# A change to a kernel

A Trainium2 kernel in Tile for eight cores. Each change is traced through the code before it is run; then its result is given, and at the end why.

## The reference

~~~python
import numpy as np
import jax
import jax.numpy as jnp
def _softmax(x, axis=-1):
    return jax.nn.softmax(x, axis=axis)
def _gelu(x):
    return jax.nn.gelu(x, approximate=True)
def _silu(x):
    return jax.nn.silu(x)
def _sigmoid(x):
    return jax.nn.sigmoid(x)
def _layernorm(x, axis=-1, eps=1e-05):
    m = jnp.mean(x, axis=axis, keepdims=True)
    v = jnp.var(x, axis=axis, keepdims=True)
    return (x - m) / jnp.sqrt(v + eps)
def _scatter_add(tgt, idx, src, axis=0):
    return tgt.at[idx].add(src)
def _segment_sum(src, seg, n):
    return jax.ops.segment_sum(src, seg, n)
kernel_name = 'mk_macaron_d1_jaxref_r8_64c3c9'
def setup_float32(seed: int=0):
    np.random.seed(seed)
    _w = jnp.asarray
    def _L0_attn_setup():
        import jax, jax.numpy as jnp
        import numpy as np
        import math
        DIM = 128
        HEADS = 16
        DIM_K = DIM // HEADS
        SEQ = 256
        def _rope_tables(seq_len, dim):
            pos = jnp.arange(seq_len, dtype=jnp.float32)[:, None]
            freqs = jnp.exp(jnp.arange(0, dim, 2, dtype=jnp.float32) * (-math.log(10000.0) / dim))
            ang = pos * freqs
            return (jnp.cos(ang), jnp.sin(ang))
        def _apply_rope(x, cos, sin):
            even = x[..., ::2]
            odd = x[..., 1::2]
            return jnp.concatenate([even * cos - odd * sin, even * sin + odd * cos], axis=-1)
        key = jax.random.key(0)
        ks = jax.random.split(key, 6)
        B, S, D = (2, SEQ, DIM)
        scale = 1.0 / math.sqrt(D)
        return {'x': jax.random.normal(ks[0], (B, S, D), dtype=jnp.float32), 'wq': jax.random.normal(ks[1], (D, D), dtype=jnp.float32) * scale, 'wk': jax.random.normal(ks[2], (D, D), dtype=jnp.float32) * scale, 'wv': jax.random.normal(ks[3], (D, D), dtype=jnp.float32) * scale, 'wo_w': jax.random.normal(ks[4], (D, D), dtype=jnp.float32) * scale, 'wo_b': jax.random.normal(ks[5], (D,), dtype=jnp.float32) * 0.01}
    _L0_attn_in = _L0_attn_setup()
    def _L0_ffn_setup():
        import jax, jax.numpy as jnp
        import numpy as np
        E = 16
        K = 4
        B, S, H, I = (4, 128, 128, 256)
        key = jax.random.key(0)
        k0, k1, k2, k3 = jax.random.split(key, 4)
        scale = 0.02
        return {'hidden_states': jax.random.normal(k0, (B, S, H), jnp.float32), 'router_w': jax.random.normal(k1, (H, E), jnp.float32) * scale, 'router_b': jnp.zeros((E,), jnp.float32), 'w1': jax.random.normal(k2, (E, H, I), jnp.float32) * scale, 'b1': jnp.zeros((E, I), jnp.float32), 'w2': jax.random.normal(k3, (E, I, H), jnp.float32) * scale, 'b2': jnp.zeros((E, H), jnp.float32)}
    _L0_ffn_in = _L0_ffn_setup()
    _d = {'L0_attn_x': _L0_attn_in['x'], 'L0_attn_wq': _L0_attn_in['wq'], 'L0_attn_wk': _L0_attn_in['wk'], 'L0_attn_wv': _L0_attn_in['wv'], 'L0_attn_wo_w': _L0_attn_in['wo_w'], 'L0_attn_wo_b': _L0_attn_in['wo_b'], 'L0_ffn_router_w': _L0_ffn_in['router_w'], 'L0_ffn_router_b': _L0_ffn_in['router_b'], 'L0_ffn_w1': _L0_ffn_in['w1'], 'L0_ffn_b1': _L0_ffn_in['b1'], 'L0_ffn_w2': _L0_ffn_in['w2'], 'L0_ffn_b2': _L0_ffn_in['b2']}
    _x0 = _d['L0_attn_x']
    _d['L0_attn_x'] = jax.random.normal(jax.random.fold_in(jax.random.key(0), 1), (1, 2048, 128), dtype=_x0.dtype)
    del _x0
    return _d
def reference_float32(L0_attn_x, L0_attn_wq, L0_attn_wk, L0_attn_wv, L0_attn_wo_w, L0_attn_wo_b, L0_ffn_router_w, L0_ffn_router_b, L0_ffn_w1, L0_ffn_b1, L0_ffn_w2, L0_ffn_b2):
    def _L0_attn_ref(x, wq, wk, wv, wo_w, wo_b):
        import jax, jax.numpy as jnp
        import numpy as np
        import math
        DIM = 128
        HEADS = 16
        DIM_K = DIM // HEADS
        SEQ = 256
        def _rope_tables(seq_len, dim):
            pos = jnp.arange(seq_len, dtype=jnp.float32)[:, None]
            freqs = jnp.exp(jnp.arange(0, dim, 2, dtype=jnp.float32) * (-math.log(10000.0) / dim))
            ang = pos * freqs
            return (jnp.cos(ang), jnp.sin(ang))
        def _apply_rope(x, cos, sin):
            even = x[..., ::2]
            odd = x[..., 1::2]
            return jnp.concatenate([even * cos - odd * sin, even * sin + odd * cos], axis=-1)
        B, S, D = x.shape
        cos, sin = _rope_tables(S, D)
        Q = _apply_rope(jnp.einsum('bsd,ed->bse', x, wq), cos, sin)
        K = _apply_rope(jnp.einsum('bsd,ed->bse', x, wk), cos, sin)
        V = jnp.einsum('bsd,ed->bse', x, wv)
        Q = Q.reshape(B, S, HEADS, DIM_K).transpose(0, 2, 1, 3)
        K = K.reshape(B, S, HEADS, DIM_K).transpose(0, 2, 1, 3)
        V = V.reshape(B, S, HEADS, DIM_K).transpose(0, 2, 1, 3)
        scores = jnp.einsum('bhqd,bhkd->bhqk', Q, K) / math.sqrt(DIM_K)
        weights = jax.nn.softmax(scores, axis=-1)
        out = jnp.einsum('bhqk,bhkd->bhqd', weights, V)
        out = out.transpose(0, 2, 1, 3).reshape(B, S, D)
        return jnp.einsum('bsd,ed->bse', out, wo_w) + wo_b
    def _L0_ffn_ref(hidden_states, router_w, router_b, w1, b1, w2, b2):
        import jax, jax.numpy as jnp
        import numpy as np
        E = 16
        K = 4
        B, S, H, I = (4, 128, 128, 256)
        b, s, h = hidden_states.shape
        logits = hidden_states @ router_w + router_b
        probs = jax.nn.softmax(logits, axis=-1)
        topw, topi = jax.lax.top_k(probs, K)
        topw = topw / jnp.sum(topw, axis=-1, keepdims=True)
        combine = jnp.sum(jax.nn.one_hot(topi, E, dtype=hidden_states.dtype) * topw[..., None], axis=2)
        x = hidden_states.reshape(b * s, h)
        c = combine.reshape(b * s, E)
        def body(acc, expert):
            w1e, b1e, w2e, b2e, ce = expert
            hmid = jax.nn.gelu(x @ w1e + b1e, approximate=False)
            return (acc + (hmid @ w2e + b2e) * ce[:, None], None)
        out, _ = jax.lax.scan(body, jnp.zeros_like(x), (w1, b1, w2, b2, c.T))
        return out.reshape(b, s, h)
    x = L0_attn_x
    x = x + 0.5 * _L0_ffn_ref(_layernorm(x, axis=-1), L0_ffn_router_w, L0_ffn_router_b, L0_ffn_w1, L0_ffn_b1, L0_ffn_w2, L0_ffn_b2)
    x = x + _L0_attn_ref(_layernorm(x, axis=-1), L0_attn_wq, L0_attn_wk, L0_attn_wv, L0_attn_wo_w, L0_attn_wo_b)
    x = x + 0.5 * _L0_ffn_ref(_layernorm(x, axis=-1), L0_ffn_router_w, L0_ffn_router_b, L0_ffn_w1, L0_ffn_b1, L0_ffn_w2, L0_ffn_b2)
    return x
_drawn_inputs = setup_float32
def setup_float32(seed=0):
    import zlib
    import numpy as np
    out = dict(_drawn_inputs(seed))
    spreads = {'L0_ffn_router_b': (0.0, 0.1), 'L0_ffn_b1': (0.0, 0.8), 'L0_ffn_b2': (0.0, 0.1)}
    factors = {'L0_attn_wo_b': 4.698, 'L0_ffn_w1': 2.998, 'L0_ffn_w2': 2.694}
    for name, (base, spread) in spreads.items():
        noise = np.random.default_rng([zlib.crc32(name.encode()), seed]).standard_normal(out[name].shape)
        drawn = base * np.exp(spread * noise) if base else spread * noise
        out[name] = jnp.asarray(drawn.astype(out[name].dtype))
    for name, factor in factors.items():
        out[name] = (out[name] * factor).astype(out[name].dtype)
    return out
def setup_inputs():
    return {k: jnp.asarray(v).astype(jnp.bfloat16) for k, v in setup_float32(0).items()}
def reference(**inputs):
    out = reference_float32(**{k: v.astype(jnp.float32) for k, v in inputs.items()})
    return jax.tree.map(lambda v: v.astype(jnp.bfloat16), out)
~~~

## The kernel

This version passes the check below.

~~~python
import math
import numpy as np
import concourse.bass as bass
from concourse import mybir
BF = mybir.dt.bfloat16
F32 = mybir.dt.float32
U32 = mybir.dt.uint32
ALU = mybir.AluOpType
ACTF = mybir.ActivationFunctionType
AX = mybir.AxisListType
E, I, H = 16, 256, 128
NH, DK = 16, 8
KC = 128 + NH * 9
LIMIT = 70.0
GROUPS = [list(range(8))]
def input_shard_spec():
    return {"L0_attn_x": (None, ("core_a", "core_b", "hbm"), None)}
def _rope_table():
    pos = np.arange(2048, dtype=np.float32)[:, None]
    freqs = np.exp(np.arange(0, 128, 2, dtype=np.float32) * (-math.log(10000.0) / 128)).astype(np.float32)
    ang = (pos * freqs).astype(np.float32)
    cos, sin = np.cos(ang), np.sin(ang)
    out = np.zeros((8, 128, 2, 256), np.float32)
    for r in range(8):
        for t in range(2):
            rows = r * 256 + 2 * np.arange(128) + t
            for half in range(2):
                out[r, half * 64:(half + 1) * 64, 0, t * 128:(t + 1) * 128] = cos[rows].T
                out[r, half * 64:(half + 1) * 64, 1, t * 128:(t + 1) * 128] = sin[rows].T
    return out.reshape(8, 128, 512)
def _consts():
    ident = np.eye(128, dtype=np.float32)
    mask = np.zeros((128, 4), np.float32)
    mask[np.arange(128), (np.arange(128) // 8) % 4] = 1.0
    iota = np.tile(np.arange(16, dtype=np.uint32), (128, 4)).view(np.float32)
    return np.concatenate([ident, mask, iota], axis=1)
def kernel(tc, ins, outs):
    nc = tc.nc
    ET = mybir.EngineType
    x_in = ins["L0_attn_x"]
    rope_dram = nc.inline_tensor(_rope_table(), name="rope_tab")
    const_dram = nc.inline_tensor(_consts(), name="const_tab")
    from contextlib import ExitStack
    with ExitStack() as ctx:
        P = ctx.enter_context(tc.sbuf_pool(name="persist", bufs=1))
        W = ctx.enter_context(tc.sbuf_pool(name="work", bufs=2))
        HB = ctx.enter_context(tc.sbuf_pool(name="hid", bufs=6))
        JB = ctx.enter_context(tc.sbuf_pool(name="hidj", bufs=10))
        SM = ctx.enter_context(tc.sbuf_pool(name="small", bufs=4))
        PB = ctx.enter_context(tc.sbuf_pool(name="probs", bufs=4))
        PSP = ctx.enter_context(tc.psum_pool(name="ps", bufs=1))
        count = [0]
        def bank(b, shape, nm, dt=F32):
            count[0] += 1
            return PSP.tile(shape, dt, name=f"{nm}_{count[0]}", offset=2048 * b)
        x_bf = P.tile([128, 2, H], BF, name="x_bf")
        cst = P.tile([128, 196], F32, name="cst")
        ident = cst[:, 0:128]
        maskj = cst[:, 128:132]
        iota4 = cst[:, 132:196].bitcast(U32).rearrange("p (j e) -> p j e", j=4)
        b1p = P.tile([128, I], BF, name="b1p")
        b1T = P.tile([128, 2, E], F32, name="b1T")
        ind = [P.tile([128, 4, 128], BF, name=f"ind{u}") for u in range(4)]
        warm = P.tile([128, 512], BF, name="warm")
        econ = P.tile([128, 3], F32, name="econ")
        nhalf = P.tile([128, 1], F32, name="nhalf")
        w1 = [P.tile([128, 4, I], BF, name=f"w1_{j}") for j in range(4)]
        w2 = [P.tile([128, 4, I], BF, name=f"w2_{j}") for j in range(4)]
        rw = P.tile([128, E], BF, name="rw")
        rwf = P.tile([128, E], F32, name="rwf")
        identb = P.tile([128, 128], BF, name="identb")
        maskT = P.tile([128, 4, 128], BF, name="maskT")
        rb = P.tile([128, E], BF, name="rb")
        b2r = P.tile([16, H], BF, name="b2r")
        wraw = P.tile([128, 4, 128], BF, name="wraw")
        wob = P.tile([128, H], BF, name="wob")
        rope = P.tile([128, 2, 256], F32, name="rope")
        nc.vector.memset(warm[:], 0.0)
        nc.vector.memset(b1p[:], 0.0)
        nc.gpsimd.memset(nhalf[:], -0.5)
        nc.gpsimd.memset(econ[:], math.e)
        def load_w1(j, eng):
            eng.dma_start(out=w1[j][:], in_=ins["L0_ffn_w1"][4 * j:4 * j + 4, :, :].rearrange("e h i -> h e i"))
        def load_w2(j, eng):
            eng.dma_start(out=w2[j][:], in_=ins["L0_ffn_w2"][4 * j:4 * j + 4, :, :].rearrange("e (p c) h -> p e (c h)", c=2))
        def row(ap, n):
            return ap.rearrange("(o e) -> o e", o=1).broadcast_to([128, n])
        pid = nc.partition_id()
        nc.sync.dma_start(out=x_bf[:], in_=x_in[0, :, :].rearrange("(p t) h -> p t h", t=2))
        nc.scalar.dma_start(out=b1p[0:16, :], in_=ins["L0_ffn_b1"][:, :])
        nc.sync.dma_start(out=cst[:], in_=const_dram[:, :])
        for i, n in enumerate(("wq", "wk", "wv", "wo_w")):
            nc.gpsimd.dma_start(out=wraw[:, i, :], in_=ins["L0_attn_" + n][:, :])
        load_w1(0, nc.sync)
        nc.sync.dma_start(out=rw[:], in_=ins["L0_ffn_router_w"][:, :])
        nc.sync.dma_start(out=rb[:], in_=row(ins["L0_ffn_router_b"][:], E))
        nc.scalar.preload_act_table(ACTF.Gelu)
        load_w1(1, nc.sync)
        load_w1(2, nc.sync)
        load_w2(0, nc.sync)
        nc.sync.dma_start(out=b2r[:], in_=ins["L0_ffn_b2"][:, :])
        load_w1(3, nc.sync)
        load_w2(1, nc.sync)
        load_w2(2, nc.sync)
        load_w2(3, nc.sync)
        nc.vector.tensor_copy(out=identb[:], in_=ident)
        nc.sync.dma_start(out=rope[:].rearrange("p a b -> p (a b)"), in_=rope_dram[bass.ds(pid, 1), :, :].rearrange("o p f -> (o p) f"))
        nc.sync.dma_start(out=wob[:], in_=row(ins["L0_attn_wo_b"][:], H))
        def ind_copy(u):
            nc.scalar.copy(out=ind[u][:], in_=ident[:, 4 * u:4 * u + 4].unsqueeze(2).broadcast_to([128, 4, 128]))
        pool_pid = nc.gpsimd.partition_id()
        pool_slot = [(pool_pid + (i + 1)) % 8 for i in range(7)]
        def warm_up(n, b):
            wps = bank(b, [128, 512], "wps")
            for _ in range(n):
                nc.tensor.matmul(wps[:], lhsT=warm[:, 0:128], rhs=warm[:], start=True, stop=True)
        warm_up(6, 7)
        def ln_stats(src):
            st = SM.tile([128, 6], F32, tag="st", name="st")
            nc.vector.bn_stats(out=st[:], in_=src)
            mv = SM.tile([128, 2], F32, tag="mv", name="mv")
            nc.vector.bn_aggr(out=mv[:], in_=st[:])
            rs = SM.tile([128, 1], F32, tag="rs", name="rs")
            ve = SM.tile([128, 1], F32, tag="ve", name="ve")
            nc.vector.tensor_scalar_add(ve[:], mv[:, 1:2], 1e-5)
            nc.gpsimd.tensor_tensor(out=rs[:], in0=ve[:], in1=nhalf[:], op=ALU.pow)
            return mv, rs
        def ln_apply(src, dst, mv, rs):
            nc.vector.tensor_scalar(out=dst, in0=src, scalar1=mv[:, 0:1], scalar2=rs[:], op0=ALU.subtract, op1=ALU.mult)
        class Moe:
            def __init__(self, t, xs, nm, xT, ps, hps, pos, engs, share=()):
                self.share = share
                self.t, self.xs, self.nm = t, xs, f"{nm}{t}"
                self.ps, self.hps, self.pos = ps, hps, pos
                self.xTf_copy, self.c_copy = engs
                self.hT, self.hp, self.po, self.added, self.pooled = {}, {}, {}, 0, False
                self.xT = xT[:, t * 128:(t + 1) * 128]
                self.acc = [P.tile([128, H], F32, name=f"acc{self.nm}_{k}") for k in range(3)]
            def pre(self):
                mv, rs = ln_stats(self.xs)
                yield
                xn = W.tile([128, H], F32, tag="xn", name="xn")
                ln_apply(self.xs, xn[:], mv, rs)
                ch = bank(self.ps, [128, 512], "ch")
                pt, pl, pc, pb = ch[:, 0:128], ch[:, 128:144], ch[0:16, 144:272], ch[:, 272:400]
                nc.tensor.transpose(out=pt, in_=xn[:], identity=ident)
                nc.vector.tensor_copy(out=self.xT, in_=pt)
                xTf = W.tile([128, H], F32, tag="xTf", name="xTf")
                self.xTf_copy(out=xTf[:], in_=pt)
                yield
                nc.tensor.matmul(pl, lhsT=xTf[:], rhs=rwf[:], start=True, stop=True)
                lg = SM.tile([128, E], F32, tag="lg", name="lg")
                nc.vector.tensor_tensor(out=lg[:], in0=pl, in1=rb[:], op=ALU.add)
                v8 = SM.tile([128, 8], F32, tag="v8", name="v8")
                nc.vector.max(out=v8[:], in_=lg[:])
                z = SM.tile([128, 3], F32, tag="z", name="z")
                nc.vector.tensor_tensor(out=z[:], in0=v8[:, 1:4], in1=v8[:, 0:1].broadcast_to([128, 3]), op=ALU.subtract)
                ez = P.tile([128, 4], F32, name=f"ez{self.nm}")
                nc.gpsimd.memset(ez[:, 0:1], 1.0)
                nc.gpsimd.tensor_tensor(out=ez[:, 1:4], in0=econ[:], in1=z[:], op=ALU.pow)
                i8 = SM.tile([128, 8], U32, tag="i8", name="i8")
                nc.vector.max_index(out=i8[:], in_max=v8[:], in_values=lg[:])
                eq = SM.tile([128, 4, E], F32, tag="eq", name="eq")
                nc.vector.tensor_tensor(out=eq[:], in0=iota4, in1=i8[:, 0:4].unsqueeze(2).broadcast_to([128, 4, E]), op=ALU.is_equal)
                ssum = SM.tile([128, 1], F32, tag="ssum", name="ssum")
                nc.vector.tensor_reduce(out=ssum[:], in_=ez[:], axis=AX.X, op=ALU.add)
                eqw = SM.tile([128, 4, E], F32, tag="eqw", name="eqw")
                nc.vector.tensor_tensor(out=eqw[:], in0=eq[:], in1=ez[:].unsqueeze(2).broadcast_to([128, 4, E]), op=ALU.mult)
                ri = SM.tile([128, 1], F32, tag="ri", name="ri")
                nc.vector.reciprocal(out=ri[:], in_=ssum[:])
                em = SM.tile([128, E], F32, tag="em", name="em")
                nc.vector.tensor_reduce(out=em[:], in_=eqw[:].rearrange("p j e -> p e j"), axis=AX.X, op=ALU.add)
                self.cw = P.tile([128, E], F32, name=f"cw{self.nm}")
                nc.vector.tensor_scalar(out=self.cw[:], in0=em[:], scalar1=ri[:], scalar2=0.5, op0=ALU.mult, op1=ALU.mult)
                yield
                nc.tensor.transpose(out=pc, in_=self.cw[:], identity=ident)
                cT = SM.tile([16, 128], BF, tag="cT", name="cT")
                self.c_copy(out=cT[:], in_=pc)
                yield
                nc.tensor.matmul(pb, lhsT=cT[:], rhs=b2r[:], start=True, stop=True)
                pbS = W.tile([128, H], F32, tag="pbS", name="pbS")
                self.c_copy(out=pbS[:], in_=pb)
                self.pool_add(pbS)
                yield
            def bias(self, u):
                hp = bank(self.hps[u], [128, 2, 4, 128], "hp")
                for c in range(2):
                    nc.tensor.matmul(hp[:, c, :, :], lhsT=b1p[:].rearrange("e (p c) -> e c p", c=2)[:, c, :],
                                     rhs=ind[u][:], start=True, stop=True, skip_group_check=True)
                self.hp[u] = hp
            def l1(self, u):
                if u not in self.hp:
                    self.bias(u)
                hp = self.hp.pop(u)
                for c in range(2):
                    for ee in range(4):
                        wt = w1[u][:, ee, :].rearrange("h (p c) -> h c p", c=2)
                        nc.tensor.matmul(hp[:, c, ee, :], lhsT=wt[:, c, :], rhs=self.xT, start=False, stop=True,
                                         skip_group_check=True)
                hT = HB.tile([128, 2, 4, 128], BF, tag="hT", name="hT")
                nc.scalar.activation(out=hT[:].rearrange("p c e n -> p (c e n)"), in_=hp[:].rearrange("p c e n -> p (c e n)"), func=ACTF.Gelu)
                self.hT[u] = [[hT[:, c, ee, :] for c in range(2)] for ee in range(4)]
            def l2(self, u):
                hT = self.hT.pop(u)
                po = self.po[u] = bank(self.pos[u], [128, 4, H], "po")
                for ee in range(4):
                    for c in range(2):
                        nc.tensor.matmul(po[:, ee, :], lhsT=hT[ee][c], rhs=w2[u][:, ee, c * 128:(c + 1) * 128],
                                         start=(c == 0), stop=(c == 1))
            def pool_add(self, what):
                acc = self.acc[2][:]
                nc.gpsimd.tensor_tensor(out=acc, in0=acc if self.pooled else self.xs, in1=what[:], op=ALU.add)
                self.pooled = True
            def add(self, u):
                po = self.po.pop(u)
                self.added += 1
                for ee in range(4):
                    e = 4 * u + ee
                    cw = self.cw[:, e:e + 1]
                    if ee == 3 and u in self.share:
                        tmp = W.tile([128, H], F32, tag="tmp", name="tmp")
                        nc.scalar.activation(out=tmp[:], in_=po[:, ee, :], func=ACTF.Copy, scale=cw)
                        self.pool_add(tmp)
                        continue
                    acc = self.acc[ee % 2]
                    if self.added == 1 and ee < 2:
                        nc.vector.tensor_scalar(out=acc[:], in0=po[:, ee, :], scalar1=cw, scalar2=None, op0=ALU.mult)
                    else:
                        nc.vector.scalar_tensor_tensor(out=acc[:], in0=po[:, ee, :], scalar=cw, in1=acc[:],
                                                       op0=ALU.mult, op1=ALU.add)
                    if ee == 1 and self.added == 4:
                        nc.vector.tensor_tensor(out=acc[:], in0=acc[:], in1=self.acc[2][:], op=ALU.add)
            def final(self, dst):
                nc.vector.tensor_tensor(out=dst, in0=self.acc[0][:], in1=self.acc[1][:], op=ALU.add)
        def joint(ms, xT, e, b):
            u, ee = e // 4, e % 4
            hp = bank(b, [128, 2, 256], "hj")
            hT = JB.tile([128, 2, 256], BF, tag="hj", name="hj")
            for c in range(2):
                nc.tensor.matmul(hp[:, c, :], lhsT=w1[u][:, ee, :].rearrange("h (p c) -> h c p", c=2)[:, c, :], rhs=xT[:], start=True, stop=True)
            for c in range(2):
                nc.scalar.activation(out=hT[:, c, :], in_=hp[:, c, :], func=ACTF.Gelu, bias=b1T[:, c, e:e + 1])
            for m in ms:
                m.hT.setdefault(u, []).append([hT[:, c, m.t * 128:(m.t + 1) * 128] for c in range(2)])
        def step(g, n=1):
            for _ in range(n):
                next(g, None)
        wT = P.tile([128, 6, 128], BF, name="wT")
        def prep_bias():
            pw = bank(5, [128, 2, 128], "pw", BF)
            for c in range(2):
                nc.tensor.transpose(out=pw[:, c, :], in_=b1p[:].rearrange("e (p c) -> e c p", c=2)[:, c, :], identity=identb[:])
            nc.scalar.copy(out=b1T[:], in_=pw[:, :, 0:E])
        def prep_weights(b):
            pw = bank(b, [128, 4, 128], "pw", BF)
            for i in range(4):
                nc.tensor.transpose(out=pw[:, i, :], in_=wraw[:, i, :], identity=identb[:])
            yield
            for i in range(2):
                pt = pw[:, i, :].rearrange("p (e two) -> p two e", two=2)
                nc.scalar.copy(out=wT[:, 2 * i, :].rearrange("p (two e) -> p two e", two=2), in_=pt)
                nc.scalar.mul(wT[:, 2 * i + 1, 0:64], pt[:, 1, :], -1.0)
                nc.scalar.copy(out=wT[:, 2 * i + 1, 64:128], in_=pt[:, 0, :])
            nc.scalar.copy(out=wT[:, 4:6, :], in_=pw[:, 2:4, :])
            yield
        x1 = [P.tile([128, H], F32, name=f"x1_{t}") for t in range(2)]
        kv_own = [P.tile([128, KC + 2 * t], BF, name=f"kv_own{t}") for t in range(2)]
        kv_rem = [P.tile([128, 8, KC + 2 * t], BF, name=f"kv_rem{t}") for t in range(2)]
        qmax = P.tile([NH, 1], F32, name="qmax")
        kv_ord = [[P.tile([128, KC], BF, name=f"kv_ord{t}_{i}") for i in range(7)] for t in range(2)]
        qm = [P.tile([128, 4, 128], BF, name=f"qm{t}") for t in range(2)]
        for t in range(2):
            nc.gpsimd.memset(kv_own[t][:, 128:], 1.0)
        def heads(ap, d):
            return ap.rearrange("p (h d) -> p h d", h=NH)
        qTs = []
        hm = P.tile([128, NH], BF, name="hm")
        with nc.allow_low_precision("0 and 1"):
            nc.vector.tensor_reduce(out=hm[:], in_=heads(ident, 8), axis=AX.X, op=ALU.add)
        def norms(tiles, b, dst):
            sq = W.tile([128, 2, 128], BF, tag="sq", name="sq")
            for i in range(2):
                nc.vector.tensor_tensor(out=sq[:, i, :], in0=tiles[i][:, 0:128], in1=tiles[i][:, 0:128], op=ALU.mult)
            yield
            ps = bank(b, [NH, 256], "norms")
            nc.tensor.matmul(ps[:], lhsT=hm[:], rhs=sq[:].rearrange("p a b -> p (a b)"), start=True, stop=True)
            nc.vector.tensor_reduce(out=dst, in_=ps[:], axis=AX.X, op=ALU.max)
        def qkv(t, cc, qb):
            mv, rs = ln_stats(x1[t][:])
            xn = W.tile([128, H], BF, tag="xnb", name="xnb")
            ln_apply(x1[t][:], xn[:], mv, rs)
            pt = bank(qb[0], [128, 128], "qkvt", BF)[:]
            nc.tensor.transpose(out=pt, in_=xn[:], identity=identb[:])
            xT2 = W.tile([128, H], BF, tag="xT2", name="xT2")
            nc.vector.tensor_copy(out=xT2[:], in_=pt)
            yield
            pk = bank(qb[0], [128, 2, 128], "kps")
            for ab in range(2):
                nc.tensor.matmul(pk[:, ab, :], lhsT=wT[:, 2 + ab, :], rhs=xT2[:], start=True, stop=True)
            t1 = W.tile([128, 2, 128], F32, tag="t1", name="t1")
            nc.vector.tensor_tensor(out=t1[:], in0=pk[:], in1=rope[:, :, t * 128:(t + 1) * 128], op=ALU.mult)
            nc.vector.tensor_tensor(out=kv_own[t][:, 0:128], in0=t1[:, 0, :], in1=t1[:, 1, :], op=ALU.add)
            pv_ = bank(qb[2], [128, 128], "vps")
            nc.tensor.matmul(pv_[:], lhsT=xT2[:], rhs=wT[:, 4, :], start=True, stop=True)
            nc.scalar.copy(out=heads(kv_own[t][:, 128:KC], 9)[:, :, 0:8], in_=heads(pv_[:], 8))
            def q_mm():
                pq = bank(qb[1], [128, 2, 128], "qps")
                for ab in range(2):
                    nc.tensor.matmul(pq[:, ab, :], lhsT=wT[:, ab, :], rhs=xT2[:], start=True, stop=True)
                return pq
            if t == 1:
                yield from norms([kv_own[0], kv_own[1]], qb[0], kv_own[1][0:NH, KC:KC + 1])
            if qb[1] != qb[0]:
                pq = q_mm()
            recv = cc.sems[t]
            inc = cc.remote_dma_broadcast_einops(kv_rem[t][:], kv_own[t][:], remote_sem=recv, repeat="R p f -> S p R f")
            cc.wait_inc(recv, inc, acquire=[kv_rem[t][:]])
            if qb[1] == qb[0]:
                yield
                pq = q_mm()
            t2 = W.tile([128, 2, 128], F32, tag="t2", name="t2")
            nc.vector.tensor_tensor(out=t2[:], in0=pq[:], in1=rope[:, :, t * 128:(t + 1) * 128], op=ALU.mult)
            qT = W.tile([128, 128], BF, tag="qT", name="qT")
            nc.vector.tensor_tensor(out=qT[:], in0=t2[:, 0, :], in1=t2[:, 1, :], op=ALU.add)
            nc.vector.tensor_tensor(out=qm[t][:], in0=qT[:].unsqueeze(1).broadcast_to([128, 4, 128]), in1=maskT[:], op=ALU.mult)
            qTs.append(qT)
            if t == 1:
                yield from norms(qTs, qb[0], qmax[:])
            yield
        def reorder(t):
            for i in range(7):
                nc.gpsimd.tensor_copy(out=kv_ord[t][i][:], in_=kv_rem[t][:, bass.ds(pool_slot[i], 1), 0:KC].rearrange("p o f -> p (o f)"))
        scale = 1.0 / math.sqrt(DK)
        att = [P.tile([128, H], BF, name=f"att{t}") for t in range(2)]
        x2 = [P.tile([128, H], F32, name=f"x2_{t}") for t in range(2)]
        xw = [P.tile([128, H], F32, name=f"xw_{t}") for t in range(2)]
        class Attn:
            lag = []
            turn = 0
            def __init__(self, qt):
                self.qt = qt
                self.pv = bank(4 + qt, [128, NH, 9], "pv")
                self.n = 0
            def half(self, src):
                half, kT, vv = self.n % 2, src[:, 0:128], heads(src[:, 128:KC], 9)
                first, last = self.n == 0, self.n == 31
                self.n += 1
                sc = bank((0, 6, 2)[Attn.turn % 3], [128, 2, 4, 128], "sc")
                Attn.turn += 1
                for gg in range(2):
                    g = 2 * half + gg
                    nc.tensor.matmul(sc[:, gg, :, :], lhsT=kT[32 * g:32 * g + 32, :], rhs=qm[self.qt][32 * g:32 * g + 32, :, :], start=True, stop=True)
                pr = PB.tile([128, 8, 128], BF, tag="pr", name="pr")
                nc.scalar.activation(out=pr[:], in_=sc[:].rearrange("p a b c -> p (a b) c"), func=ACTF.Exp, scale=scale)
                def pv():
                    for hh in range(8):
                        h = 8 * half + hh
                        nc.tensor.matmul(self.pv[:, h, :], lhsT=pr[:, hh, :], rhs=vv[:, h, :], start=(first and hh == 0), stop=(last and hh == 7), skip_group_check=True)
                Attn.lag.append(pv)
                while len(Attn.lag) > 2:
                    Attn.lag.pop(0)()
            @staticmethod
            def drain():
                while Attn.lag:
                    Attn.lag.pop(0)()
        FB = ctx.enter_context(tc.sbuf_pool(name="fallback", bufs=1))
        def safe_heads():
            kmax = FB.tile([NH, 1], F32, name="kmax")
            nc.vector.tensor_reduce(out=kmax[:], in_=kv_rem[1][0:NH, :, KC:KC + 1], axis=AX.XY, op=ALU.max)
            ok = FB.tile([NH, 1], F32, name="ok")
            nc.vector.tensor_scalar(out=ok[:], in0=kmax[:], scalar1=qmax[:], scalar2=(LIMIT / scale) ** 2, op0=ALU.mult, op1=ALU.is_lt)
            ones = FB.tile([NH, 128], F32, name="ones")
            nc.vector.memset(ones[:], 1.0)
            ps = bank(5, [128, 1], "safe")
            yield
            nc.tensor.matmul(ps[:], lhsT=ones[:], rhs=ok[:], start=True, stop=True)
            safe = FB.tile([128, 1], mybir.dt.int32, name="safe")
            nc.vector.tensor_copy(out=safe[:], in_=ps[:])
            nc.vector.tensor_scalar(out=unsafe[:], in0=ps[:], scalar1=NH - 0.5, scalar2=None, op0=ALU.is_lt)
            yield
            yield nc.values_load(safe[0:1, 0:1], engines=(ET.DVE, ET.Pool, ET.SP), min_val=0, max_val=NH, skip_runtime_bounds_check_because="a count of heads")
        unsafe = FB.tile([128, 1], U32, name="unsafe")
        att_max = [FB.tile([128, H], BF, name=f"att_max{t}") for t in range(2)]
        for t in range(2):
            nc.gpsimd.memset(att_max[t][:], 0.0)
        q_dram = nc.dram_tensor("q_scratch", [2, 128, 128], BF, kind="Internal")
        k_dram = nc.dram_tensor("k_scratch", [128, 16, 128], BF, kind="Internal")
        v_dram = nc.dram_tensor("v_scratch", [128, 16, 128], BF, kind="Internal")
        def fallback(srcs):
            dma = nc.sync.dma_start
            qn = []
            with nc.allow_non_contiguous_dma("a transpose through DRAM"):
                for t in range(2):
                    dma(out=q_dram[t, :, :], in_=qTs[t][:])
                    qb = FB.tile([128, 128], BF, name=f"fqb{t}")
                    dma(out=qb[:], in_=q_dram[t, :, :].rearrange("d q -> q d"))
                    qn.append(FB.tile([128, 128], F32, name=f"fq{t}"))
                    nc.vector.tensor_copy(out=qn[t][:], in_=qb[:])
                for i, src in enumerate(srcs):
                    dma(out=k_dram[:, i, :], in_=src[:, 0:128])
                    vc = FB.tile([128, 128], BF, tag="fvc", name="fvc")
                    nc.vector.tensor_copy(out=heads(vc[:], 8), in_=heads(src[:, 128:KC], 9)[:, :, 0:8])
                    dma(out=v_dram[:, i, :].rearrange("d k -> k d"), in_=vc[:])
            for h in range(NH):
                kv_bc = []
                for nm, dram in (("k", k_dram), ("v", v_dram)):
                    bc = FB.tile([128, 8, 2048], BF, tag="fbc" + nm, name="fbc" + nm)
                    for d in range(8):
                        dma(out=bc[:, d, :], in_=dram[8 * h + d:8 * h + d + 1, :, :].rearrange("o i k -> o (i k)").broadcast_to([128, 2048]))
                    kv_bc.append(bc)
                k_bc, v_bc = kv_bc
                for t in range(2):
                    sc = FB.tile([128, 2048], F32, tag="fsc", name="fsc")
                    for d in range(8):
                        q = qn[t][:, 8 * h + d:8 * h + d + 1]
                        if d == 0:
                            nc.vector.tensor_scalar(out=sc[:], in0=k_bc[:, d, :], scalar1=q, scalar2=None, op0=ALU.mult)
                        else:
                            nc.vector.scalar_tensor_tensor(out=sc[:], in0=k_bc[:, d, :], scalar=q, in1=sc[:], op0=ALU.mult, op1=ALU.add)
                    mx = FB.tile([128, 1], F32, tag="fmx", name="fmx")
                    nc.vector.tensor_reduce(out=mx[:], in_=sc[:], axis=AX.X, op=ALU.max)
                    nc.vector.tensor_scalar(out=sc[:], in0=sc[:], scalar1=mx[:], scalar2=scale, op0=ALU.subtract, op1=ALU.mult)
                    pr = FB.tile([128, 2048], F32, tag="fpr", name="fpr")
                    nc.gpsimd.tensor_tensor(out=pr[:], in0=econ[:, 0:1].broadcast_to([128, 2048]), in1=sc[:], op=ALU.pow)
                    o = FB.tile([128, 10], F32, tag="fo", name="fo")
                    nc.vector.tensor_reduce(out=o[:, 8:9], in_=pr[:], axis=AX.X, op=ALU.add)
                    for d in range(8):
                        w = FB.tile([128, 2048], F32, tag="fw", name="fw")
                        nc.vector.tensor_tensor(out=w[:], in0=pr[:], in1=v_bc[:, d, :], op=ALU.mult)
                        nc.vector.tensor_reduce(out=o[:, d:d + 1], in_=w[:], axis=AX.X, op=ALU.add)
                    nc.vector.reciprocal(out=o[:, 9:10], in_=o[:, 8:9])
                    nc.vector.tensor_scalar(out=att_max[t][:, 8 * h:8 * h + 8], in0=o[:, 0:8], scalar1=o[:, 9:10], scalar2=None, op0=ALU.mult)
        def post(qt, at):
            pv = at.pv
            rc = SM.tile([128, NH], F32, tag="rc", name="rc")
            nc.vector.reciprocal(out=rc[:], in_=pv[:, :, 8])
            nc.vector.tensor_tensor(out=heads(att[qt][:], 8), in0=pv[:, :, 0:8], in1=rc[:].unsqueeze(2).broadcast_to([128, NH, DK]), op=ALU.mult)
            nc.vector.copy_predicated(out=att[qt][:], mask=unsafe[:].broadcast_to([128, H]), data=att_max[qt][:])
            yield
            ps = bank(4 + qt, [128, 512], "wops")
            pt, po = ps[:, 0:64].bitcast(BF), ps[:, 64:192]
            nc.tensor.transpose(out=pt, in_=att[qt][:], identity=identb[:])
            aT = W.tile([128, H], BF, tag="aT", name="aT")
            nc.vector.tensor_copy(out=aT[:], in_=pt)
            yield
            nc.tensor.matmul(po, lhsT=aT[:], rhs=wT[:, 5, :], start=True, stop=True)
            nc.vector.tensor_tensor(out=x2[qt][:], in0=po, in1=xw[qt][:], op=ALU.add)
            yield
        ctx.enter_context(tc.manual_schedule(engines={ET.PE, ET.Activation, ET.Pool, ET.SP}))
        act, dve = nc.scalar.copy, nc.vector.tensor_copy
        xT = P.tile([128, 256], BF, name="xT_a")
        mA = Moe(0, x_bf[:, 0, :], "a", xT, 6, (0, 2, 4), (4, 5, 4, 6), (act, act), share=(1, 2))
        mB = Moe(1, x_bf[:, 1, :], "a", xT, 7, (0, 2, 0), (5, 3, 5, 4), (act, dve))
        gA, gB = mA.pre(), mB.pre()
        both = (mA, mB)
        ind_copy(0)
        step(gA)
        step(gB)
        prep_bias()
        ind_copy(1)
        nc.scalar.copy(out=rwf[:], in_=rw[:])
        ind_copy(2)
        ind_copy(3)
        nc.gpsimd.tensor_copy(out=maskT[:], in_=maskj.unsqueeze(2).broadcast_to([128, 4, 128]))
        mA.bias(0)
        step(gA)
        step(gB)
        mA.l1(0)
        step(gA)
        mA.bias(1)
        mA.l1(1)
        step(gB)
        mA.l1(2)
        joint(both, xT, 12, 0)
        step(gA)
        joint(both, xT, 13, 1)
        joint(both, xT, 14, 2)
        joint(both, xT, 15, 3)
        mA.l2(0)
        mA.add(0)
        mA.l2(1)
        step(gA)
        mA.add(1)
        mB.l1(0)
        mA.l2(2)
        mA.add(2)
        step(gB)
        mA.l2(3)
        mA.add(3)
        mA.final(x1[0][:])
        mB.l1(1)
        step(gB)
        pw = prep_weights(5)
        step(pw)
        step(pw)
        mB.l1(2)
        with tc.collective(replica_groups=GROUPS, shared_outs=[kv_rem[0][:], kv_rem[1][:]], sems=2) as cc:
            qA, qB = qkv(0, cc, (6, 7, 1)), qkv(1, cc, (5, 5, 5))
            mB.l2(3)
            mB.l2(0)
            step(qA)
            mB.l2(1)
            step(qA)
            a0 = Attn(0)
            a0.half(kv_own[0])
            a0.half(kv_own[0])
            mB.add(3)
            mB.l2(2)
            for u in (0, 1, 2):
                mB.add(u)
            reorder(0)
            mB.final(x1[1][:])
            for i in range(7):
                a0.half(kv_ord[0][i])
                a0.half(kv_ord[0][i])
                if i > 1:
                    step(qB)
            reorder(1)
        for t in range(2):
            nc.gpsimd.tensor_tensor(out=xw[t][:], in0=x1[t][:], in1=wob[:], op=ALU.add)
        srcs = [kv_own[0], kv_own[1]] + [kv_ord[t][i] for t in range(2) for i in range(7)]
        a0.half(kv_own[1])
        a0.half(kv_own[1])
        for i in range(7):
            a0.half(kv_ord[1][i])
            a0.half(kv_ord[1][i])
            if i == 1:
                checks = safe_heads()
                step(checks)
            if i == 2:
                step(checks)
            if i == 3:
                safe = next(checks)
            if i == 4:
                with tc.If(safe < NH):
                    fallback(srcs)
        a1 = Attn(1)
        xT = P.tile([128, 256], BF, name="xT_b")
        mA = Moe(0, x2[0][:], "b", xT, 4, (6, 2, 6, 2), (4, 0, 1, 4), (dve, dve), share=(2,))
        mB = Moe(1, x2[1][:], "b", xT, 5, (6, 2, 6, 2), (0, 1, 4, 0), (dve, act))
        both = (mA, mB)
        def rest(m, t, at):
            yield from post(t, at)
            yield from m.pre()
        rA, rB = rest(mA, 0, a0), rest(mB, 1, a1)
        for i, src in enumerate(srcs):
            a1.half(src)
            a1.half(src)
            if i >= 1:
                step(rA)
        for _ in rA:
            pass
        mA.bias(0)
        Attn.drain()
        y = [P.tile([128, H], BF, name=f"y{t}") for t in range(2)]
        yall = [P.tile([128, 8, H], BF, name=f"yall{t}") for t in range(2)]
        with tc.collective(replica_groups=GROUPS, shared_outs=[yall[0][:], yall[1][:]], sems=2) as cc:
            def send(t):
                inc = cc.remote_dma_broadcast_einops(yall[t][:], y[t][:], remote_sem=cc.sems[t], repeat="R p f -> S p R f")
                cc.wait_inc(cc.sems[t], inc, acquire=[yall[t][:]])
            step(rB)
            mA.l1(0)
            step(rB)
            mA.bias(1)
            step(rB)
            mA.l1(1)
            mA.l2(0)
            step(rB)
            mA.l1(2)
            step(rB)
            mA.l2(1)
            mA.l1(3)
            step(rB)
            mA.add(0)
            mB.l1(0)
            mA.l2(2)
            mA.add(1)
            mA.add(2)
            mB.l1(1)
            mA.l2(3)
            mA.add(3)
            mA.final(y[0][:])
            send(0)
            step(rB)
            mB.l2(0)
            mB.add(0)
            mB.l1(2)
            mB.l2(1)
            mB.add(1)
            step(rB)
            mB.l1(3)
            mB.l2(2)
            mB.add(2)
            mB.l2(3)
            mB.add(3)
            mB.final(y[1][:])
            send(1)
        for t in range(2):
            nc.sync.dma_start(out=outs[0][0, :, :].rearrange("(r p t) h -> t p r h", r=8, t=2)[t], in_=yall[t][:])
~~~

## The check

Each version is built for the chip and then run in the instruction-level simulator with its race detector on. The run must end, and the outputs must be finite and agree with the reference within bounds. A version can fail by a data race, a semaphore race, a deadlock, NaN or inf, wrong values, a read of memory that it has not written, or a refusal by the build. The simulator fills memory that was never written with NaN and refuses most reads of bytes that still belong to an earlier tile. Tile gives a tile its slot at its first write; tiles of one tag take their slots in the order in which the code first writes them, while other ready work may be reordered; a deadlock over slots is found when the kernel is built.

## Change 1, to the kernel above

~~~diff
--- before.py
+++ after.py
@@ -376,7 +376,7 @@
             nc.tensor.matmul(ps[:], lhsT=ones[:], rhs=ok[:], start=True, stop=True)
             safe = FB.tile([128, 1], mybir.dt.int32, name="safe")
             nc.vector.tensor_copy(out=safe[:], in_=ps[:])
-            nc.vector.tensor_scalar(out=unsafe[:], in0=ps[:], scalar1=NH - 0.5, scalar2=None, op0=ALU.is_lt)
+            nc.vector.tensor_scalar(out=unsafe[:], in0=ps[:], scalar1=NH + 0.5, scalar2=None, op0=ALU.is_lt)
             yield
             yield nc.values_load(safe[0:1, 0:1], engines=(ET.DVE, ET.Pool, ET.SP), min_val=0, max_val=NH, skip_runtime_bounds_check_because="a count of heads")
         unsafe = FB.tile([128, 1], U32, name="unsafe")
~~~

### Trace

1. The diff has one hunk, inside `safe_heads()`. The threshold of `nc.vector.tensor_scalar(out=unsafe[:], in0=ps[:], ..., op0=ALU.is_lt)` goes from `NH - 0.5` = 15.5 to `NH + 0.5` = 16.5. It touches the PSUM tile `ps` (bank 5, [128, 1] F32) as input and `unsafe` ([128, 1] U32, SBUF) as output. No shape, bank, tag, semaphore or instruction count changes.

2. Legality: is the new operand acceptable? 16.5 is an fp32 immediate, as 15.5 was, and the Trainium skill gives instruction immediates as fp32. There is one PSUM tensor input and an SBUF output. This closes at the line itself; nothing in it gives the build a new reason to refuse.

3. Values of `ps`: `ok` holds 1.0 or 0.0 on 16 partitions, from `op0=ALU.mult, op1=ALU.is_lt`. `ones` is [16, 128] of 1.0, so `nc.tensor.matmul(ps[:], lhsT=ones[:], rhs=ok[:], start=True, stop=True)` puts the count of safe heads, 0 to 16, on all 128 partitions. With 16 safe heads the old test 16 < 15.5 gives 0; the new test 16 < 16.5 gives 1. With 15 safe heads both give 1. With 0 both give 1. So `unsafe` is now 1 for every possible input.

4. Who reads `unsafe`? Only `nc.vector.copy_predicated(out=att[qt][:], mask=unsafe[:].broadcast_to([128, H]), data=att_max[qt][:])` in `post`. An always-true mask replaces all 128 columns of `att[qt]`, just written from `pv`, with `att_max[qt]`, for qt = 0 and qt = 1.

5. What does `att_max` hold? Two writers exist: `nc.gpsimd.memset(att_max[t][:], 0.0)` and, in `fallback`, the last `tensor_scalar` of each head. The second runs only under `with tc.If(safe < NH)`. The register `safe` comes from `tensor_copy(out=safe[:], in_=ps[:])`, which the diff leaves alone, so the branch still needs a count below 16.

6. Does the fallback run on the check's inputs? `scale` = 1/sqrt(8), so `LIMIT / scale` is about 198 and its square about 39200. `norms` forms per-head squared norms of K and Q over 8 dims. After layernorm and weights drawn with scale 1/sqrt(128), elements have variance near 1, and the rotation keeps pair energy. A squared norm averages 8, and the largest of some tens of thousands is roughly 40 to 60. The product is a few thousand at most, well under 39200. Every head is safe, `safe` = 16, and 16 < 16 is false. The fallback is skipped and `att_max` remains 0.0.

7. Could that be a read of unwritten memory or NaN instead? The memset covers all of `att_max[t]`, [128, 128] BF, before the predicated copy, under Tile's tracked dependency. `unsafe` is written once by the altered line. So the read is of defined zeros, finite, and this suspicion closes at the memset.

8. Consequence downstream: `att[qt]` = 0, its transpose `aT` = 0, `po` = 0, and `x2[qt]` = `xw[qt]` = `x1` + `wob`. The whole attention term of `x = x + _L0_attn_ref(...)` disappears on both query tiles of all eight cores; only its bias survives.

9. Is the loss large enough to see? V elements have variance near 1. Averaging over 2048 keys with score deviation near 1 leaves about sqrt(3/2048), roughly 0.04, per output element; the correlation of K and V through the same token adds somewhat where the rotation is slow. `wo_w` keeps the size, so the missing term is about 0.04 to 0.06 against x near 1. `x2` then feeds the second router, where close logits (deviation near 0.23) can swap a top-4 expert; with `w1` and `w2` scaled up, a swap moves elements by about 0.1. The error is a few percent overall, well above bf16 rounding of 0.2 to 0.4 percent. The numeric bounds of the check are not printed, so this margin is estimated.

10. Remaining places: engine order, PSUM bank 5 use, the two collectives and their waits are identical in form. The hunk changes data only, so no race, semaphore or slot question arises from it.

11. Weighing: the one fault is certain on every schedule: the mask is always true while the branch that would fill `att_max` is skipped, so attention is replaced by zeros. The forecast is finite, wrong outputs; the only doubt is whether loose bounds would tolerate a missing term of a few percent.

Verdict before the run: it gives wrong values (chance of passing: 7 in 100).

### Result

The version gave wrong values.

~~~text
AssertionError: relative error 9.887353e-02 > 2e-2
assert 0.09887352535667507 < 0.02
~~~

## Why change 1 failed

Another version passed the same check. Against the failing version:

~~~diff
--- before.py
+++ after.py
@@ -11,7 +11,7 @@
 E, I, H = 16, 256, 128
 NH, DK = 16, 8
 KC = 128 + NH * 9
-LIMIT = 70.0
+LIMIT = 8.0
 GROUPS = [list(range(8))]
 def input_shard_spec():
     return {"L0_attn_x": (None, ("core_a", "core_b", "hbm"), None)}
@@ -376,7 +376,7 @@
             nc.tensor.matmul(ps[:], lhsT=ones[:], rhs=ok[:], start=True, stop=True)
             safe = FB.tile([128, 1], mybir.dt.int32, name="safe")
             nc.vector.tensor_copy(out=safe[:], in_=ps[:])
-            nc.vector.tensor_scalar(out=unsafe[:], in0=ps[:], scalar1=NH + 0.5, scalar2=None, op0=ALU.is_lt)
+            nc.vector.tensor_scalar(out=unsafe[:], in0=ps[:], scalar1=NH - 0.5, scalar2=None, op0=ALU.is_lt)
             yield
             yield nc.values_load(safe[0:1, 0:1], engines=(ET.DVE, ET.Pool, ET.SP), min_val=0, max_val=NH, skip_runtime_bounds_check_because="a count of heads")
         unsafe = FB.tile([128, 1], U32, name="unsafe")
~~~

The altered line writes `unsafe` as the count of safe heads `is_lt` a threshold. The count in `ps` runs from 0 to 16. With `NH + 0.5` = 16.5 the comparison is true for every count, so `unsafe` is always 1. The branch that fills the alternative, `with tc.If(safe < NH)`, still needs a count below 16.

When all 16 heads are safe, `fallback(srcs)` is skipped and `att_max` keeps the zeros of `nc.gpsimd.memset(att_max[t][:], 0.0)`. In `post`, `copy_predicated` then overwrites the computed `att[qt]` with those zeros. The attention output becomes zero, so `x2` is `xw`, which is `x1` plus `wob`, and the message reports a relative error of 9.887353e-02 against 2e-2. The fallback was skipped on at least one core. For a count below 16 both thresholds give 1, so on such a core this version does what the first kernel does, and the first kernel, which differs only in this line, passes.

The rule comes from the code: mask and branch must agree on the same count. The restored `NH - 0.5` makes 16 < 15.5 false and 15 < 15.5 true, exactly matching `safe < NH`; this cures the fault. The passing version also lowers `LIMIT` to 8.0, so a head is safe only below 8 squared times 8 = 512, and its fallback may run. That change alone does not make mask and branch agree at a count of 16; the one-line comparison is with the first kernel, which passes with `LIMIT = 70.0`. The memset, the branch and the predicated copy stand unchanged in the passing kernel, protected by that agreement. A chip would compute the same wrong values (not run), since the arithmetic is the program's own.

The trace in hindsight. The forecast was right. Step 3 decided it, by finding the mask 1 for every count, and steps 4 to 6 carried it to zeros replacing attention. Step 9 is false in size: "The error is a few percent overall", while the message gives 9.887353e-02, about 9.9 percent; step 11 repeats "a few percent". The threshold of step 6 recounts exactly: 70 squared times 8 is 39200. Its norm products and the magnitudes of step 9 were guesses about the drawn inputs. The result settles the doubt about the bounds, since the limit is 2e-2, and, beside the first kernel's pass, it shows the fallback skipped on at least one core; that it was skipped on all eight, as steps 6 and 8 have it, is not shown.

To carry over. When a change moves the threshold of a mask that selects a fallback's buffer, evaluate the mask and the branch that fills that buffer at every boundary count, and see what the buffer holds where the two disagree.
